# A change to a kernel

A Trainium2 kernel in raw Bass. Each change is traced through the code before it is run; then its result is given, and at the end why.

## The inputs

From the reference program:

~~~python
kernel_name = 'mk_conv_preact_d1_conv_nhwc768_8fdda3'
_drawn_inputs = setup_inputs
def setup_inputs(seed: int = 0):
    np.random.seed(seed)
    _w = jnp.asarray
    def _rec_inputs():
        import jax
        import jax.numpy as jnp
        _gk = jax.random.key(seed)
        x = 7.572e-06 + 1 * jax.random.normal(jax.random.fold_in(_gk, 1), (64, 14, 14, 768), jnp.float32)
        return x
    x = _rec_inputs()
    def _L0_conv_setup():
        import jax, jax.numpy as jnp
        import numpy as np
        B, H, W = (64, 14, 14)
        DIM, NH, LORA = (768, 12, 4)
        HD = DIM // NH
        key = jax.random.key(seed)
        ks = jax.random.split(key, 12)
        s = 0.02
        return {'x': jax.random.normal(ks[0], (B, H, W, DIM), dtype=jnp.float32), 'qkv_w': jax.random.normal(ks[1], (3 * DIM, DIM), dtype=jnp.float32) * s, 'qkv_b': jax.random.normal(ks[2], (3 * DIM,), dtype=jnp.float32) * s, 'proj_w': jax.random.normal(ks[3], (DIM, DIM), dtype=jnp.float32) * s, 'proj_b': jax.random.normal(ks[4], (DIM,), dtype=jnp.float32) * s, 'la_q': jax.random.normal(ks[5], (LORA, DIM), dtype=jnp.float32) * s, 'lb_q': jax.random.normal(ks[6], (DIM, LORA), dtype=jnp.float32) * s, 'la_v': jax.random.normal(ks[7], (LORA, DIM), dtype=jnp.float32) * s, 'lb_v': jax.random.normal(ks[8], (DIM, LORA), dtype=jnp.float32) * s, 'rel_pos_h': jax.random.normal(ks[9], (2 * H - 1, HD), dtype=jnp.float32) * s, 'rel_pos_w': jax.random.normal(ks[10], (2 * W - 1, HD), dtype=jnp.float32) * s}
    _L0_conv_all = _L0_conv_setup()
    _L0_conv_in = {k: v for k, v in _L0_conv_all.items() if k in ('qkv_w', 'qkv_b', 'proj_w', 'proj_b', 'la_q', 'lb_q', 'la_v', 'lb_v', 'rel_pos_h', 'rel_pos_w', )}
    del _L0_conv_all
    return {
        "x": x,
        "L0_conv_qkv_w": _L0_conv_in["qkv_w"],
        "L0_conv_qkv_b": _L0_conv_in["qkv_b"],
        "L0_conv_proj_w": _L0_conv_in["proj_w"],
        "L0_conv_proj_b": _L0_conv_in["proj_b"],
        "L0_conv_la_q": _L0_conv_in["la_q"],
        "L0_conv_lb_q": _L0_conv_in["lb_q"],
        "L0_conv_la_v": _L0_conv_in["la_v"],
        "L0_conv_lb_v": _L0_conv_in["lb_v"],
        "L0_conv_rel_pos_h": _L0_conv_in["rel_pos_h"],
        "L0_conv_rel_pos_w": _L0_conv_in["rel_pos_w"],
    }
def setup_inputs(seed=0):
    import zlib
    import numpy as np
    out = dict(_drawn_inputs(seed))
    spreads = {}
    factors = {'L0_conv_qkv_b': 5.121,
     'L0_conv_proj_b': 2.778,
     'L0_conv_la_q': 8.0,
     'L0_conv_lb_q': 8.0,
     'L0_conv_la_v': 8.0,
     'L0_conv_lb_v': 8.0,
     'L0_conv_rel_pos_h': 8.0,
     'L0_conv_rel_pos_w': 8.0}
    for name, (base, spread) in spreads.items():
        noise = np.random.default_rng([zlib.crc32(name.encode()), seed]).standard_normal(out[name].shape)
        drawn = base * np.exp(spread * noise) if base else spread * noise
        out[name] = jnp.asarray(drawn.astype(out[name].dtype))
    for name, factor in factors.items():
        out[name] = (out[name] * factor).astype(out[name].dtype)
    return out
~~~

## The kernel

This version passes the check below. Parts that the changes do not touch are left out, as marked.

~~~python
from contextlib import ExitStack
import concourse.bass as bass
from concourse import mybir
F32 = mybir.dt.float32
F16 = mybir.dt.float16
U32 = mybir.dt.uint32
ALU = mybir.AluOpType
ACT = mybir.ActivationFunctionType
AX = mybir.AxisListType
RMAX = bass.bass_isa.ReduceOp.max
B, H, W, C = 64, 14, 14, 768
NH, HD = 12, 64
LORA = 4
GROUPS = 32
EPS = 1e-5
PAIRS = B // 2
TOK = H * W
HALF = TOK // 2
NT = 2 * TOK
CT = C // 128
HP = NH // 2
GP = C // GROUPS // CT
SW = H * 2 * HP
RC = 3
RCH = (H + RC - 1) // RC
REL_ONE = 4096.0
REL_EXP = float(8.0 / REL_ONE)
SCALE = HD ** -0.5
PHASE1 = [("Q", 0, 0), ("S", 1, 5, 1), ("T", 1, 5, 0), ("N", 1, 5, 1), ("P", 1, 4, 1),
          ("Q", 0, 1), ("T", 1, 5, 1), ("P", 1, 5, 0), ("Q", 0, 2), ("P", 1, 5, 1),
          ("Q", 0, 3), ("Q", 0, 4), ("Y", 1, 0),
          ("Q", 0, 5), ("Y", 1, 1), ("Z", 1, 0), ("Y", 1, 2), ("Z", 1, 1), ("R", 0, 0), ("Y", 1, 3),
          ("Z", 1, 2), ("R", 0, 1), ("Y", 1, 4), ("Z", 1, 3), ("R", 0, 2), ("R", 0, 3),
          ("Y", 1, 5), ("Z", 1, 4), ("R", 0, 4), ("K", 0, 0), ("Z", 1, 5), ("V", 0, 0), ("S", 0, 0, 0),
          ("N", 0, 0, 0), ("VX", 0, 0)]
NEXT = {1: ([("X", -1, 0)], [("X", -1, 1)]), 2: ([("X", -1, 2)], [("X", -1, 3)]),
        3: ([("X", -1, 4), ("X", -1, 5), ("M", -1, 0)], [("G", -1, 0)]), 4: ([("G", -1, 1)], [("H", -1, 0)]),
        5: ([("H", -1, 1), ("H", -1, 2)], [])}
def phase2():
    out = []
    for hp in range(1, HP):
        h = hp - 1
        middle, end = NEXT[hp]
        out += [("K", 0, hp), ("S", 0, h, 1), ("T", 0, h, 0), ("N", 0, h, 1)]
        if h:
            out.append(("P", 0, h - 1, 1))
        out += [("V", 0, hp)] + middle + [("S", 0, hp, 0), ("T", 0, h, 1), ("N", 0, hp, 0), ("P", 0, h, 0),
                         ("VX", 0, hp)] + end
    return out
MIDDLE = PHASE1 + phase2()
FIRST = [s for s in MIDDLE if s[1] != 1]
LAST = [s for s in MIDDLE if s[1] != -1]
TAIL = [s for s in MIDDLE if s[1] == 1]
LEAD = [s for s in MIDDLE if s[1] == -1]
RING_KINDS = ("Q", "K", "V", "VX", "R", "Y", "Z", "X", "G")
RING_STEPS = [s for s in MIDDLE if s[0] in RING_KINDS]
PER_PAIR = {"Q": 6, "K": 6, "V": 6, "VX": 6, "R": RCH, "Y": 6, "Z": 6, "X": 6, "G": 2}
def ring_bank(step):
    n = RING_STEPS.index(step)
    return (n + (n >= RING_STEPS.index(("Q", 0, 2))) + (n >= RING_STEPS.index(("Q", 0, 4)))) % 3
def ring_before(order, before, n):
    bank = ring_bank(order[n])
    for s in reversed(order[:n]):
        if s[0] in RING_KINDS and ring_bank(s) == bank:
            return s, 0
    for s in reversed(before):
        if s[0] in RING_KINDS and ring_bank(s) == bank:
            return s, 1
    return None, 0
class Turn:
    def __init__(self, q, par, half):
        self.q, self.par, self.half = q, par, half
    def of(self, old):
        if old == 0:
            return self
        if self.par == 0:
            return Turn(self.q - old, 1, self.half - (1 if old == 1 else 0))
        return Turn(self.q - old, 0, self.half + (1 if old == -1 else 0))
def wait(eng, sem, per, q, k):
    if isinstance(q, int):
        if per * q + k > 0:
            eng.wait_ge(sem, per * q + k)
    else:
        eng.wait_ge(sem, q * per + k)
def walk(eng, steps, loop_pairs=PAIRS - 2):
    steps(LEAD, [], Turn(-1, 1, -1))
    steps(FIRST, LEAD, Turn(0, 0, 0))
    with eng.Fori(0, loop_pairs // 2) as it:
        steps(MIDDLE, MIDDLE, Turn(it * 2 + 1, 1, it))
        steps(MIDDLE, MIDDLE, Turn(it * 2 + 2, 0, it + 1))
    n = loop_pairs + 1
    steps(LAST, MIDDLE, Turn(n, n % 2, n // 2))
    steps(TAIL, LAST, Turn(n + 1, (n + 1) % 2, (n + 1) // 2))
def build(nc, x, qkv_w, qkv_b, proj_w, proj_b, la_q, lb_q, la_v, lb_v, rel_h, rel_w, out, pairs=PAIRS):
    V, A, T, G = nc.vector, nc.scalar, nc.tensor, nc.gpsimd
    with ExitStack() as keep:
        def sb(stack, name, shape, dt):
            return stack.enter_context(nc.sbuf_tensor(name, shape, dt))
        w_hi = sb(keep, "w_hi", [128, CT, 4 * C], F16)
        w_lo = sb(keep, "w_lo", [128, CT, 4 * C], F16)
        rt_hi = sb(keep, "rt_hi", [128, 2, H, 64], F16)
        rt_lo = sb(keep, "rt_lo", [128, 2, H, 64], F16)
        k_one = sb(keep, "k_one", [128, 2, 2, NT], F16)
        k_two = sb(keep, "k_two", [128, 2, 2, NT], F16)
        ident = sb(keep, "ident", [128, 128], F32)
        gmean = sb(keep, "gmean", [128, 128], F32)
        bias = sb(keep, "bias", [128, 24], F32)
        pw = sb(keep, "pw", [128, 5], F32)
        inv = sb(keep, "inv", [128, 5], F32)
        exp_scale = sb(keep, "exp_scale", [128, 1], F32)
        neg_scale = sb(keep, "neg_scale", [128, 1], F32)
        rel_scale = sb(keep, "rel_scale", [128, 1], F32)
        rel_hi_scale = sb(keep, "rel_hi_scale", [128, 1], F32)
        y_scale = sb(keep, "y_scale", [128, 1], F32)
        prepare(nc, locals())
        attend(nc, locals(), pairs)
    return nc
def prepare(nc, g):
    V, A, T, G, sb = g["V"], g["A"], g["T"], g["G"], g["sb"]
    w_hi, w_lo, rt_hi, rt_lo, k_one = g["w_hi"], g["w_lo"], g["rt_hi"], g["rt_lo"], g["k_one"]
    ident, gmean, bias, pw, inv = g["ident"], g["gmean"], g["bias"], g["pw"], g["inv"]
    NR = 2 * H - 1
    with ExitStack() as own:
# ... lines 124 to 136 left out
        ring = own.enter_context(nc.psum_tensor("prep_ring", [128, 4, 512], F32))
        lora_ps = own.enter_context(nc.psum_tensor("lora_ps", [128, 4, 512], F32))
        sem = lambda name: own.enter_context(nc.semaphore(name))
# ... lines 140 to 144 left out
        turned, hi_made, lo_made = sem("turned"), sem("hi_made"), sem("lo_made")
# ... lines 146 to 149 left out
        @block.sync
        def _(sp):
            for i, src in enumerate([g["qkv_w"][0:C], g["qkv_w"][C:2 * C], g["qkv_w"][2 * C:3 * C], g["proj_w"]]):
                sp.dma_start(stage[:, CT * i:CT * i + CT, :],
                             src.rearrange("(j p) c -> p j c", p=128)).then_inc(w_in[i], 16)
        @block.scalar
        def _(act):
            act.dma_start(la[:, 0, :], g["la_q"]).then_inc(small_in, 16)
            act.dma_start(la[:, 1, :], g["la_v"]).then_inc(small_in, 16)
            act.dma_start(lbT[:, 0, :], g["lb_q"].rearrange("c r -> r c"),
                          allow_slow_non_contiguous=True).then_inc(small_in, 16)
            act.dma_start(lbT[:, 1, :], g["lb_v"].rearrange("c r -> r c"),
                          allow_slow_non_contiguous=True).then_inc(small_in, 16)
            act.dma_start(bias[:, 0:18], g["qkv_b"].rearrange("(j p) -> p j", p=128),
                          allow_slow_non_contiguous=True).then_inc(small_in, 16)
            act.dma_start(bias[:, 18:24], g["proj_b"].rearrange("(j p) -> p j", p=128),
                          allow_slow_non_contiguous=True).then_inc(small_in, 16)
            for copy in range(2):
                act.dma_start(rel[:, 0, copy, :], g["rel_h"]).then_inc(small_in, 16)
                act.dma_start(rel[:, 1, copy, :], g["rel_w"]).then_inc(small_in, 16)
            act.wait_ge(scaled, 1)
            for n, (grp, t, j0) in enumerate(turns):
                act.wait_ge(turned, n + 1)
                A.activation(w_hi[:, t, 128 * j0:128 * j0 + 384], ring[:, n % 4, 0:384], ACT.Copy,
                             scale=inv[:, grp:grp + 1]).then_inc(hi_made, 1)
            act.wait_ge(rel_ps_done, 1)
            for ax in range(2):
                A.activation(rel16[:, 0, ax, :], lora_ps[:, ax, 0:TOK], ACT.Copy,
                             scale=inv[:, 4:5]).then_inc(rel_hi_made, 1)
        @block.gpsimd
        def _(pool):
            count = [0]
            def step(ins):
                count[0] += 1
                ins.then_inc(pool_step, 1)
                pool.wait_ge(pool_step, count[0])
            step(G.memset(ident[:, :], 0.0))
            step(G.affine_select(out=ident[:, :], in_=ident[:, :], compare_op=ALU.not_equal, fill=1.0, base=0,
                                 pattern=[[-1, 128]], channel_multiplier=1))
            step(G.memset(gmean[:, :], 1.0 / GP))
            view = gmean[:, :].rearrange("p (a b) -> p a b", b=GP)
            step(G.affine_select(out=view, in_=view, compare_op=ALU.is_ge, fill=0.0, base=0,
                                 pattern=[[-GP, 128 // GP], [0, GP]], channel_multiplier=1))
            step(G.affine_select(out=view, in_=view, compare_op=ALU.is_ge, fill=0.0, base=GP - 1,
                                 pattern=[[GP, 128 // GP], [0, GP]], channel_multiplier=-1))
            step(G.memset(pick[:, :, :], 0.0))
            step(G.affine_select(out=pick[:, :, :], in_=pick[:, :, :], compare_op=ALU.not_equal, fill=1.0,
                                 base=1 - H, pattern=[[-1, H], [1, H]], channel_multiplier=1))
            step(G.memset(onehot[:, :], 0.0))
            for quad in range(4):
                view = onehot[:, :].rearrange("p (h w) -> p h w", h=H)
                pattern = [[-1, H], [0, W]] if quad % 2 == 0 else [[0, H], [-1, W]]
                for part in range(2):
                    step(G.affine_select(out=view, in_=view, compare_op=ALU.not_equal, fill=REL_ONE,
                                         base=-(32 * quad + 16 * part), pattern=pattern, channel_multiplier=1))
            step(G.memset(mask[:, :], 0.0))
            for at in range(16, 128, 16):
                step(G.affine_select(out=mask[:, :], in_=mask[:, :], compare_op=ALU.is_ge,
                                     fill=float(at // 16 % 2), base=at - 1, pattern=[[0, 1]],
                                     channel_multiplier=-1))
            G.memset(mx[:, :], 0.0).then_inc(consts_made, 1)
            pool.wait_ge(maxima, 1)
            G.partition_all_reduce(top[:, :], mx[:, :], 128, RMAX).then_inc(reduced, 1)
            pool.wait_ge(reduced, 1)
            for slot in range(2):
                for image in range(2):
                    keys = slice(TOK * image, TOK * image + TOK)
                    step(G.tensor_copy(k_one[64:128, slot, 0, keys], onehot[64:128, :]))
                    step(G.tensor_copy(k_one[0:64, slot, 1, keys], onehot[0:64, :]))
        @block.vector
        def _(dve):
            count = [0]
            def step(ins):
                count[0] += 1
                ins.then_inc(dve_step, 1)
                dve.wait_ge(dve_step, count[0])
            V.memset(expo[:, :], 0x7F800000)
            V.memset(rt_hi[:, :, :, :], 0.0)
            step(V.memset(rt_lo[:, :, :, :], 0.0))
            for n, j in enumerate(lora_tiles):
                dve.wait_ge(w_in[j // CT], 16)
                dve.wait_ge(lora_done, n + 1)
                V.tensor_tensor(stage[:, j, :].rearrange("p (a c) -> p a c", a=2),
                                stage[:, j, :].rearrange("p (a c) -> p a c", a=2),
                                lora_ps[:, 2 * (n % 2):2 * (n % 2) + 2, 0:384], ALU.add).then_inc(merged, 1)
            dve.wait_ge(merged, 12)
            dve.wait_ge(consts_made, 1)
            dve.wait_ge(w_in[1], 16)
            dve.wait_ge(w_in[3], 16)
            dve.wait_ge(small_in, 16 * 10)
            for i in range(4):
                V.tensor_reduce(mx[:, i:i + 1], stage[:, CT * i:CT * i + CT, :], AX.XY, ALU.max,
                                apply_absolute_value=True)
                V.tensor_reduce(bmx[:, i:i + 1], bias[:, CT * i:CT * i + CT], AX.X, ALU.max,
                                apply_absolute_value=True)
            step(V.tensor_reduce(mx[0:NR, 4:5], rel[:, :, 0, :], AX.XY, ALU.max, apply_absolute_value=True))
            step(V.tensor_tensor(mx[:, 0:3], mx[:, 0:3], bmx[:, 0:3], ALU.max))
            V.tensor_scalar(mx[:, :], mx[:, :], 1e-30, None, ALU.max).then_inc(maxima, 1)
            dve.wait_ge(reduced, 1)
            step(V.tensor_tensor(pw[:, :].bitcast(U32), top[:, :].bitcast(U32), expo[:, :], ALU.bitwise_and))
            step(V.tensor_scalar(tmp[:, :], pw[:, 4:5], 0.125, None, ALU.mult))
            step(V.tensor_tensor(pw[:, 1:2], pw[:, 1:2], tmp[:, :], ALU.max))
            step(V.reciprocal(inv[:, :], pw[:, :]))
            for i in range(3):
                step(V.tensor_scalar(bias[:, CT * i:CT * i + CT], bias[:, CT * i:CT * i + CT],
                                     inv[:, i:i + 1], None, ALU.mult))
            step(V.scalar_tensor_tensor(g["exp_scale"][:, :], pw[:, 0:1], SCALE, pw[:, 1:2], ALU.mult, ALU.mult))
            step(V.tensor_scalar(g["neg_scale"][:, :], g["exp_scale"][:, :], -1.0, None, ALU.mult))
            step(V.scalar_tensor_tensor(g["rel_scale"][:, :], pw[:, 4:5], REL_EXP, inv[:, 1:2], ALU.mult, ALU.mult))
            step(V.tensor_tensor(g["rel_hi_scale"][:, :], g["rel_scale"][:, :], mask[:, :], ALU.mult))
            step(V.tensor_tensor(g["y_scale"][:, :], pw[:, 3:4], pw[:, 2:3], ALU.mult))
            V.tensor_copy(tmp[:, :], pw[:, 0:1]).then_inc(scaled, 1)
            for n, (grp, t, j0) in enumerate(turns):
                dve.wait_ge(hi_made, n + 1)
                V.scalar_tensor_tensor(w_lo[:, t, 128 * j0:128 * j0 + 384], ring[:, n % 4, 0:384],
                                       inv[:, grp:grp + 1], w_hi[:, t, 128 * j0:128 * j0 + 384],
                                       ALU.mult, ALU.subtract).then_inc(lo_made, 1)
            for ax in range(2):
                dve.wait_ge(rel_hi_made, ax + 1)
                V.scalar_tensor_tensor(rel16[:, 1, ax, :], lora_ps[:, ax, 0:TOK], inv[:, 4:5],
                                       rel16[:, 0, ax, :], ALU.mult, ALU.subtract).then_inc(rel_lo_made, 1)
            dve.wait_ge(rel_lo_made, 2)
            for part, table in enumerate((rt_hi, rt_lo)):
                for head in range(2):
                    for at in (32 * head, 32 * head + 16):
                        rows = slice(64 * head, 64 * head + 64)
                        V.tensor_copy(table[rows, :, :, at:at + H],
                                      rel16[rows, part, :, :].rearrange("p a (r k) -> p a r k", r=H))
        @block.tensor
        def _(pe):
            pe.wait_ge(small_in, 16 * 10)
            pe.wait_ge(pool_step, 7)
            for n, j in enumerate(lora_tiles):
                if n >= 2:
                    pe.wait_ge(merged, n - 1)
                which, jj = n // CT, n % CT
                for half in range(2):
                    last = T.matmul(lora_ps[:, 2 * (n % 2) + half, 0:384],
                                    lbT[:, which, 128 * jj:128 * jj + 128],
                                    la[:, which, 384 * half:384 * half + 384], start=True, stop=True)
                last.then_inc(lora_done, 1)
            pe.wait_ge(merged, 12)
            for ax in range(2):
                last = T.matmul(lora_ps[:, ax, 0:TOK], rel[:, ax, :, :].rearrange("r c d -> r (c d)"),
                                pick[:, :, :].rearrange("r a b -> r (a b)"), start=True, stop=True)
            last.then_inc(rel_ps_done, 1)
            pe.wait_ge(w_in[1], 16)
            pe.wait_ge(w_in[3], 16)
            for n, (grp, t, j0) in enumerate(turns):
                if n >= 4:
                    pe.wait_ge(lo_made, n - 3)
                for i in range(3):
                    if grp < 3:
                        src = stage[:, j0 + i, :].rearrange("p (a b) -> p b a", b=CT)[:, t, :]
                    else:
                        src = stage[:, j0 + i, 128 * t:128 * t + 128]
                    last = T.transpose(ring[:, n % 4, 128 * i:128 * i + 128], src, ident[:, :])
                last.then_inc(turned, 1)
def attend(nc, g, pairs):
    V, A, T, G, sb = g["V"], g["A"], g["T"], g["G"], g["sb"]
    w_hi, w_lo, rt_hi, rt_lo = g["w_hi"], g["w_lo"], g["rt_hi"], g["rt_lo"]
    k_one, k_two = g["k_one"], g["k_two"]
# ... lines 312 to 316 left out
    with ExitStack() as own:
        S = lambda name, shape, dt: sb(own, name, shape, dt)
        sem = lambda name: own.enter_context(nc.semaphore(name))
# ... lines 320 to 345 left out
        var_eps = S("var_eps", [128, 2], F32)
        rstd = S("rstd", [128, 2], F32)
        minus_half = S("minus_half", [128, 2], F32)
        ring = own.enter_context(nc.psum_tensor("ring", [128, 3, 512], F32))
        score = own.enter_context(nc.psum_tensor("score", [128, 2, 512], F32))
        pT = own.enter_context(nc.psum_tensor("pT", [128, 2, 512], F32))
        o_ps = own.enter_context(nc.psum_tensor("o_ps", [128, 512], F32))
        x_in = [sem("x_in0"), sem("x_in1")]
        y_out = [sem("y_out0"), sem("y_out1")]
        q_copied, rel_copied = sem("q_copied"), sem("rel_copied")
        y_sb_free = sem("y_sb_free")
        done = {k: sem(f"done_{k}") for k in RING_KINDS}
        read = {k: sem(f"read_{k}") for k in RING_KINDS}
        hi_made = {k: sem(f"hi_made_{k}") for k in ("Q", "K", "VX", "R")}
        scores_done, neg_max_made, exps_done, probs_ready = (
            sem("scores_done"), sem("neg_max_made"), sem("exps_done"), sem("probs_ready"))
        pT_done, pT_hi_made, pT_lo_made = sem("pT_done"), sem("pT_hi_made"), sem("pT_lo_made")
        pv_done, o_hi_made, o_lo_made = sem("pv_done"), sem("o_hi_made"), sem("o_lo_made")
        row_max_made, row_inv_made = sem("row_max_made"), sem("row_inv_made")
        minus_half_made = sem("minus_half_made")
        stats_made, dev_made, rstd_made = sem("stats_made"), sem("dev_made"), sem("rstd_made")
        group_in, normed, xn_hi_made, xn_lo_made = sem("group_in"), sem("normed"), sem("xn_hi_made"), sem("xn_lo_made")
        block = own.enter_context(nc.Block())
        @block.sync
        def _(sp):
            def load(turn):
                q = turn.q
                if not (isinstance(q, int) and q < 2):
                    wait(sp, read["Z"], 6, q - 2, 6)
                sp.dma_start(x_sb[:, turn.par], x_rows[q]).then_inc(x_in[turn.par], 16)
            def store(turn, m):
                wait(sp, read["Z"], 6, turn.q, m + 1)
                sp.dma_start(out_rows[turn.q][:, :, 128 * m:128 * m + 128],
                             y_sb[:, m % 2]).then_inc(y_out[m % 2], 16)
            def copy_q_hi(turn):
                wait(sp, hi_made["Q"], 6, turn.q, 6)
                sp.dma_start(q_two[64:128, 0], q_one[0:64, 0]).then_inc(q_copied, 16)
                sp.dma_start(q_two[0:64, 1], q_one[64:128, 1]).then_inc(q_copied, 16)
            def copy_rel(turn):
                wait(sp, read["R"], RCH, turn.q, RCH)
                for head in range(2):
                    for ax in range(2):
                        at = 64 * (1 - head) + 32 * ax
                        sp.dma_start(q_one[at:at + 32, head],
                                     rel_sb[64 * ax + 32 * head:64 * ax + 32 * head + 32]).then_inc(rel_copied, 16)
            def steps(order, before, turn):
                if order not in (LEAD, TAIL):
                    copy_q_hi(turn)
                if order not in (LEAD, FIRST):
                    for m in range(5):
                        store(turn.of(1), m)
                if order not in (LEAD, TAIL):
                    copy_rel(turn)
                if order not in (LEAD, FIRST):
                    store(turn.of(1), 5)
                if order not in (LAST, TAIL):
                    load(turn.of(-1))
                if order is not LEAD and order is not TAIL:
                    if order is not FIRST:
                        for slot in range(2):
                            wait(sp, y_out[slot], 48, turn.q, 0)
                    sp.sem_inc(y_sb_free, 1)
            walk(sp, steps, pairs - 2)
            for slot in range(2):
                sp.wait_ge(y_out[slot], 16 * 3 * pairs)
        @block.tensor
        def _(pe):
            def steps(order, before, turn):
                for n, step in enumerate(order):
                    kind, old, k = step[:3]
                    t = turn.of(old)
                    if kind in RING_KINDS:
                        bank = ring_bank(step)
                        s, ago = ring_before(order, before, n)
                        if s is not None:
                            wait(pe, read[s[0]], PER_PAIR[s[0]], turn.q - ago - s[1], s[2] + 1)
                    if kind in ("Q", "K", "V"):
                        j = CT * "QKV".index(kind) + k
                        for c in range(CT):
                            if kind == "Q" and k == 0 and c % 2 == 0:
                                wait(pe, xn_lo_made, 3, t.q, c // 2 + 1)
                            for part, (w, xx) in enumerate(((w_hi, xn_hi), (w_hi, xn_lo), (w_lo, xn_hi))):
                                last = T.matmul(ring[:, bank, 0:NT], w[:, c, 128 * j:128 * j + 128],
# ... lines 429 to 431 left out
                    elif kind == "VX":
                        wait(pe, read["V"], 6, t.q, k + 1)
                        for i in range(4):
                            last = T.transpose(ring[0:HALF, bank, 128 * i:128 * i + 128],
                                               vT[:, k % 2, HALF * i:HALF * i + HALF], ident[:, :])
                        last.then_inc(done[kind], 1)
                    elif kind == "R":
                        if k == 0:
                            wait(pe, read["Q"], 6, t.q, 6)
                        T.matmul(ring[:, bank, 0:2], w_hi[:, 0, 0:128], w_hi[:, 0, 0:2], start=True, stop=True)
                        for i, row in enumerate(range(RC * k, min(RC * k + RC, H))):
                            for part, (tab, qq) in enumerate(((rt_hi, q_one), (rt_hi, q_two), (rt_lo, q_one))):
                                for ax in range(2):
                                    for head in range(2):
                                        rows = slice(64 * head, 64 * head + 64)
                                        to = slice(64 * ax + 32 * head, 64 * ax + 32 * head + 32)
                                        grid = qq[rows, head].rearrange("p a (b h w) -> p (a b) h w", b=2, h=H)
                                        mov = grid[:, :, row, :] if ax == 0 else grid[:, :, :, row]
                                        last = T.matmul(ring[to, bank, SW * i:SW * i + SW],
                                                        tab[rows, ax, row, 32 * head:32 * head + 32], mov,
                                                        start=(part == 0), stop=(part == 2))
                        last.then_inc(done[kind], 1)
                    elif kind == "S":
                        unit = 2 * k + step[3]
                        if unit == 0:
                            wait(pe, q_copied, 32, t.q, 32)
                            wait(pe, rel_copied, 64, t.q, 64)
                        wait(pe, read["K"], 6, t.q, k + 1)
                        wait(pe, exps_done, 12, t.q, unit)
                        c0 = TOK * step[3]
                        keys = slice(c0, c0 + TOK)
                        for half in range(2):
                            qs = slice(c0 + HALF * half, c0 + HALF * half + HALF)
                            to = slice(TOK * half, TOK * half + TOK)
                            for part, (qq, kk) in enumerate(((q_one, k_one), (q_two, k_two))):
                                for head in range(2):
                                    last = T.matmul(score[0:HALF, head, to], qq[:, head, k, qs],
                                                    kk[:, k % 2, head, keys], start=(part == 0), stop=(part == 1))
                        last.then_inc(scores_done, 1)
                    elif kind == "T":
                        unit = 2 * k + step[3]
                        wait(pe, probs_ready, 12, t.q, unit + 1)
                        wait(pe, pT_lo_made, 12, t.q, unit)
                        for head in range(2):
                            for kh in range(2):
# ... lines 477 to 482 left out
                    elif kind == "P":
                        unit = 2 * k + step[3]
                        wait(pe, pT_lo_made, 12, t.q, unit + 1)
                        wait(pe, read["VX"], 6, t.q, k + 1)
                        if step[3] == 0:
                            wait(pe, o_lo_made, 6, t.q, k)
                        c0 = TOK * step[3]
                        for kh in range(2):
# ... lines 491 to 497 left out
                    elif kind == "Y":
                        if k == 0:
                            wait(pe, o_lo_made, 6, t.q, 6)
                        j = 3 * CT + k
                        for c in range(HP):
# ... lines 503 to 506 left out
                    elif kind == "Z":
                        wait(pe, read["Y"], 6, t.q, k + 1)
                        for i in range(4):
                            last = T.transpose(ring[0:HALF, bank, 128 * i:128 * i + 128],
                                               yT[:, k % 2, HALF * i:HALF * i + HALF], ident[:, :])
                        last.then_inc(done[kind], 1)
                    elif kind == "X":
                        if k == 0:
                            wait(pe, x_in[t.par], 16, t.half, 16)
                        for i in range(4):
                            src = x_sb[:, t.par, i, :].rearrange("p (a b) -> p b a", b=CT)[:, k, :]
                            last = T.transpose(ring[:, bank, HALF * i:HALF * i + HALF], src, ident[0:HALF, 0:HALF])
                        last.then_inc(done[kind], 1)
                    elif kind == "G":
                        wait(pe, group_in, 2, t.q, k + 1)
                        src = mean_var[:, :, 0] if k == 0 else spread[:, :]
                        T.matmul(ring[:, bank, 0:2], gmean[:, :], src, start=True, stop=True).then_inc(done[kind], 1)
            walk(pe, steps, pairs - 2)
        @block.scalar
        def _(act):
            def steps(order, before, turn):
                for step in order:
                    kind, old, k = step[:3]
                    t = turn.of(old)
                    bank = ring_bank(step) if kind in RING_KINDS else 0
                    if kind in ("Q", "K"):
                        wait(act, done[kind], 6, t.q, k + 1)
                        j = CT * "QK".index(kind) + k
                        for head in range(2):
                            rows = slice(64 * head, 64 * head + 64)
                            to = q_one[rows, head, k, :] if kind == "Q" else k_one[rows, k % 2, head, :]
                            last = A.activation(to, ring[rows, bank, 0:NT], ACT.Identity, bias=bias[rows, j:j + 1])
                        last.then_inc(hi_made[kind], 1)
                    elif kind == "V":
                        wait(act, done[kind], 6, t.q, k + 1)
                        A.activation(vT[:, k % 2, :], ring[:, bank, 0:NT], ACT.Copy).then_inc(read["V"], 1)
                    elif kind == "VX":
                        wait(act, done[kind], 6, t.q, k + 1)
                        if not (order is FIRST and k < 2):
                            wait(act, pv_done, 12, t.q, 2 * k - 2)
                        A.activation(v_hi[:, k % 2].rearrange("p a b -> p (a b)"), ring[0:HALF, bank, :],
                                     ACT.Copy).then_inc(hi_made[kind], 1)
                    elif kind == "R":
                        wait(act, done[kind], RCH, t.q, k + 1)
                        wait(act, read["R"], RCH, t.q, max(k - 1, 0))
                        n = SW * min(RC, H - RC * k)
                        A.activation(rel_part[:, k % 2, 0:n], ring[:, bank, 0:n], ACT.Copy,
                                     scale=rel_hi_scale[:, :]).then_inc(hi_made[kind], 1)
                    elif kind == "N":
                        unit = 2 * k + step[3]
                        wait(act, neg_max_made, 12, t.q, unit + 1)
                        for i in range(4):
                            head, half = i // 2, i % 2
                            last = A.activation(prob[:, step[3], head, half, :],
                                                score[0:HALF, head, TOK * half:TOK * half + TOK], ACT.Exp,
                                                bias=neg_max[:, step[3], i:i + 1], scale=exp_scale[0:HALF, :],
                                                accum_out=row_sum[:, step[3], i:i + 1])
                        last.then_inc(exps_done, 1)
                    elif kind == "T":
                        unit = 2 * k + step[3]
                        wait(act, pT_done, 12, t.q, unit + 1)
                        if not (order is FIRST and unit < 2):
                            wait(act, pv_done, 12, t.q, unit - 1)
                        A.activation(pT_hi[:, step[3]], pT[0:HALF, :, 0:2 * TOK], ACT.Copy).then_inc(pT_hi_made, 1)
                    elif kind == "P" and step[3] == 1:
                        wait(act, pv_done, 12, t.q, 2 * k + 2)
                        A.activation(o_hi[:, k, :], o_ps[:, 0:NT], ACT.Identity,
                                     bias=bias[:, 2 * CT + k:2 * CT + k + 1]).then_inc(o_hi_made, 1)
                    elif kind == "Y":
                        wait(act, done[kind], 6, t.q, k + 1)
                        if k >= 2:
                            wait(act, done["Z"], 6, t.q, k - 1)
                        A.activation(yT[:, k % 2, :], ring[:, bank, 0:NT], ACT.Identity,
                                     bias=bias[:, 3 * CT + k:3 * CT + k + 1],
                                     scale=y_scale[:, :]).then_inc(read["Y"], 1)
                    elif kind == "X":
                        wait(act, done[kind], 6, t.q, k + 1)
                        if k == 0:
                            wait(act, xn_lo_made, 3, t.q, 0)
                        A.activation(xT[:, k, :], ring[:, bank, 0:NT], ACT.Copy).then_inc(read["X"], 1)
                    elif kind == "H":
                        wait(act, normed, 3, t.q, k + 1)
                        two = slice(2 * k, 2 * k + 2)
                        A.activation(xn_hi[:, t.par, two], xT[:, two, :], ACT.Copy).then_inc(xn_hi_made, 1)
            walk(act, steps, pairs - 2)
        @block.gpsimd
        def _(pool):
            def steps(order, before, turn):
                for step in order:
                    if step[0] == "G" and step[2] == 1:
                        t = turn.of(step[1])
                        wait(pool, read["G"], 2, t.q, 2)
                        G.tensor_tensor(rstd[:, :], var_eps[:, :], minus_half[:, :], ALU.pow).then_inc(rstd_made, 1)
                    elif step[0] == "H":
                        t = turn.of(step[1])
                        wait(pool, xn_hi_made, 3, t.q, step[2] + 1)
                        two = slice(2 * step[2], 2 * step[2] + 2)
                        G.tensor_tensor(xn_lo[:, t.par, two], xT[:, two, :], xn_hi[:, t.par, two],
                                        ALU.subtract).then_inc(xn_lo_made, 1)
            G.memset(minus_half[:, :], -0.5).then_inc(minus_half_made, 1)
            pool.wait_ge(minus_half_made, 1)
            walk(pool, steps, pairs - 2)
        @block.vector
        def _(dve):
            def steps(order, before, turn):
                for n, step in enumerate(order):
                    kind, old, k = step[:3]
                    t = turn.of(old)
                    bank = ring_bank(step) if kind in RING_KINDS else 0
                    if kind in ("Q", "K"):
                        wait(dve, hi_made[kind], 6, t.q, k + 1)
                        j = CT * "QK".index(kind) + k
                        for head in range(2):
                            rows = slice(64 * head, 64 * head + 64)
                            other = slice(64 - 64 * head, 128 - 64 * head)
                            if kind == "Q":
                                hi, lo = q_one[rows, head, k, :], q_two[rows, head, k, :]
                            else:
                                hi, lo = k_one[rows, k % 2, head, :], k_two[other, k % 2, head, :]
                                V.tensor_copy(k_two[rows, k % 2, head, :], hi)
                            last = V.scalar_tensor_tensor(lo, ring[rows, bank, 0:NT], bias[rows, j:j + 1], hi,
                                                          ALU.add, ALU.subtract)
                        last.then_inc(read[kind], 1)
                    elif kind == "VX":
                        wait(dve, hi_made[kind], 6, t.q, k + 1)
                        V.tensor_tensor(v_lo[:, k % 2].rearrange("p a b -> p (a b)"), ring[0:HALF, bank, :],
                                        v_hi[:, k % 2].rearrange("p a b -> p (a b)"),
                                        ALU.subtract).then_inc(read[kind], 1)
                    elif kind == "R":
                        wait(dve, hi_made[kind], RCH, t.q, k + 1)
                        n_rows = min(RC, H - RC * k)
                        for ax in range(2):
# ... lines 639 to 650 left out
                    elif kind == "S":
                        unit = 2 * k + step[3]
                        wait(dve, scores_done, 12, t.q, unit + 1)
                        V.tensor_reduce(row_max[:, step[3], :],
                                        score[0:HALF, :, 0:2 * TOK].rearrange("p a (b k) -> p a b k", b=2),
                                        AX.X, ALU.max).then_inc(row_max_made, 1)
                        wait(dve, row_max_made, 12, t.q, unit + 1)
                        V.tensor_scalar(neg_max[:, step[3], :], row_max[:, step[3], :], neg_scale[0:HALF, :], None,
                                        ALU.mult).then_inc(neg_max_made, 1)
                    elif kind == "N":
                        unit = 2 * k + step[3]
                        wait(dve, exps_done, 12, t.q, unit + 1)
                        V.reciprocal(row_inv[:, step[3], :], row_sum[:, step[3], :]).then_inc(row_inv_made, 1)
                        wait(dve, row_inv_made, 12, t.q, unit + 1)
                        for i in range(4):
                            pr = prob[:, step[3], i // 2, i % 2, :]
                            last = V.tensor_scalar(pr, pr, row_inv[:, step[3], i:i + 1], None, ALU.mult)
                        last.then_inc(probs_ready, 1)
                    elif kind == "T":
                        unit = 2 * k + step[3]
                        wait(dve, pT_hi_made, 12, t.q, unit + 1)
                        V.tensor_tensor(pT_lo[:, step[3]], pT[0:HALF, :, 0:2 * TOK], pT_hi[:, step[3]],
                                        ALU.subtract).then_inc(pT_lo_made, 1)
# ... lines 674 to 697 left out
                        V.tensor_copy(mean[:, :], ring[:, bank, 0:2]).then_inc(read["G"], 1)
# ... lines 699 to 706 left out
                        V.tensor_scalar(var_eps[:, :], ring[:, bank, 0:2], EPS, None, ALU.add).then_inc(read["G"], 1)
                    elif kind == "H":
                        if k == 0:
                            wait(dve, rstd_made, 1, t.q, 1)
                        for image in range(2):
                            part = xT[:, 2 * k:2 * k + 2, TOK * image:TOK * image + TOK]
                            last = V.tensor_scalar(part, part, mean[:, image:image + 1], rstd[:, image:image + 1],
                                                   ALU.subtract, ALU.mult)
                        last.then_inc(normed, 1)
            walk(dve, steps, pairs - 2)
_INS = ["x", "L0_conv_qkv_w", "L0_conv_qkv_b", "L0_conv_proj_w", "L0_conv_proj_b", "L0_conv_la_q",
        "L0_conv_lb_q", "L0_conv_la_v", "L0_conv_lb_v", "L0_conv_rel_pos_h", "L0_conv_rel_pos_w"]
def kernel(**inputs):
    import numpy as np
    import concourse.bacc as bacc
    from concourse.bass_utils import run_bass_kernel_spmd
    nc = bacc.Bacc("TRN2", target_bir_lowering=False, num_devices=1)
    arrays, args = {}, []
    for name in _INS:
        a = np.ascontiguousarray(inputs[name])
        arrays[f"in_{name}"] = a
        args.append(nc.dram_tensor(f"in_{name}", a.shape, mybir.dt.from_np(a.dtype), kind="ExternalInput").ap())
    args.append(nc.dram_tensor("out_0", (B, H, W, C), F32, kind="ExternalOutput").ap())
    build(nc, *args)
    r = run_bass_kernel_spmd(nc, [arrays], core_ids=[0])
    return r.results[0]["out_0"]
~~~

## The check

Each version is built for the chip and then run in the instruction-level simulator with its race detector on. The run must end, and the outputs must be finite and agree with the reference within bounds. A version can fail by a data race, a semaphore race, a deadlock, NaN or inf, wrong values, a read of memory that it has not written, or a refusal by the build. The simulator fills memory that was never written with NaN and refuses most reads of bytes that still belong to an earlier tile.

## Change 1, to the kernel above

~~~diff
--- before.py
+++ after.py
@@ -33,25 +33,39 @@
           ("Z", 1, 2), ("R", 0, 1), ("Y", 1, 4), ("Z", 1, 3), ("R", 0, 2), ("R", 0, 3),
           ("Y", 1, 5), ("Z", 1, 4), ("R", 0, 4), ("K", 0, 0), ("Z", 1, 5), ("V", 0, 0), ("S", 0, 0, 0),
           ("N", 0, 0, 0), ("VX", 0, 0)]
-NEXT = {1: ([("X", -1, 0)], [("X", -1, 1)]), 2: ([("X", -1, 2)], [("X", -1, 3)]),
-        3: ([("X", -1, 4), ("X", -1, 5), ("M", -1, 0)], [("G", -1, 0)]), 4: ([("G", -1, 1)], [("H", -1, 0)]),
-        5: ([("H", -1, 1), ("H", -1, 2)], [])}
-def phase2():
+NEXT = {
+    "pe": [("", "X0 X1", "", "X2"),
+            ("", "X3 X4", "", "X5"),
+            ("", "G0", "", "G1"),
+            ("", "", "", ""),
+            ("", "", "", "")],
+    "act": [("", "X0 X1", "", "X2"),
+            ("", "X3 X4", "", "X5"),
+            ("", "", "", ""),
+            ("", "H0", "", ""),
+            ("H1", "", "", "H2")],
+    "dve": [("", "", "X0 X1", "X2"),
+            ("", "", "X3 X4", "X5 M0"),
+            ("", "G0", "", "G1"),
+            ("H0", "", "H1", ""),
+            ("", "", "H2", "")],
+}
+def phase2(engine):
     out = []
     for hp in range(1, HP):
         h = hp - 1
-        middle, end = NEXT[hp]
-        out += [("K", 0, hp), ("S", 0, h, 1), ("T", 0, h, 0), ("N", 0, h, 1)]
+        next_pair = [[(s[0], -1, int(s[1])) for s in part.split()] for part in NEXT[engine][h]]
+        big, scores = ("K", 0, hp), ("S", 0, h, 1)
+        out += [scores, big] if engine == "dve" else [big, scores]
+        out += [("T", 0, h, 0), ("N", 0, h, 1)] + next_pair[0]
         if h:
             out.append(("P", 0, h - 1, 1))
-        out += [("V", 0, hp)] + middle + [("S", 0, hp, 0), ("T", 0, h, 1), ("N", 0, hp, 0), ("P", 0, h, 0),
-                         ("VX", 0, hp)] + end
+        out += [("V", 0, hp)] + next_pair[1] + [("S", 0, hp, 0), ("T", 0, h, 1), ("N", 0, hp, 0)] + next_pair[2]
+        out += [("P", 0, h, 0), ("VX", 0, hp)] + next_pair[3]
     return out
-MIDDLE = PHASE1 + phase2()
-FIRST = [s for s in MIDDLE if s[1] != 1]
-LAST = [s for s in MIDDLE if s[1] != -1]
-TAIL = [s for s in MIDDLE if s[1] == 1]
-LEAD = [s for s in MIDDLE if s[1] == -1]
+MIDDLE = PHASE1 + phase2("pe")
+ACT_ORDER = PHASE1 + phase2("act")
+DVE_ORDER = [PHASE1[1], PHASE1[0]] + PHASE1[2:] + phase2("dve")
 RING_KINDS = ("Q", "K", "V", "VX", "R", "Y", "Z", "X", "G")
 RING_STEPS = [s for s in MIDDLE if s[0] in RING_KINDS]
 PER_PAIR = {"Q": 6, "K": 6, "V": 6, "VX": 6, "R": RCH, "Y": 6, "Z": 6, "X": 6, "G": 2}
@@ -82,15 +96,19 @@
             eng.wait_ge(sem, per * q + k)
     else:
         eng.wait_ge(sem, q * per + k)
-def walk(eng, steps, loop_pairs=PAIRS - 2):
-    steps(LEAD, [], Turn(-1, 1, -1))
-    steps(FIRST, LEAD, Turn(0, 0, 0))
+def walk(eng, steps, middle, loop_pairs):
+    first = [s for s in middle if s[1] != 1]
+    last = [s for s in middle if s[1] != -1]
+    lead = [s for s in middle if s[1] == -1]
+    tail = [s for s in middle if s[1] == 1]
+    steps("lead", lead, [], Turn(-1, 1, -1))
+    steps("first", first, lead, Turn(0, 0, 0))
     with eng.Fori(0, loop_pairs // 2) as it:
-        steps(MIDDLE, MIDDLE, Turn(it * 2 + 1, 1, it))
-        steps(MIDDLE, MIDDLE, Turn(it * 2 + 2, 0, it + 1))
+        steps("loop", middle, middle, Turn(it * 2 + 1, 1, it))
+        steps("loop", middle, middle, Turn(it * 2 + 2, 0, it + 1))
     n = loop_pairs + 1
-    steps(LAST, MIDDLE, Turn(n, n % 2, n // 2))
-    steps(TAIL, LAST, Turn(n + 1, (n + 1) % 2, (n + 1) // 2))
+    steps("last", last, middle, Turn(n, n % 2, n // 2))
+    steps("tail", tail, last, Turn(n + 1, (n + 1) % 2, (n + 1) // 2))
 def build(nc, x, qkv_w, qkv_b, proj_w, proj_b, la_q, lb_q, la_v, lb_v, rel_h, rel_w, out, pairs=PAIRS):
     V, A, T, G = nc.vector, nc.scalar, nc.tensor, nc.gpsimd
     with ExitStack() as keep:
@@ -352,7 +370,7 @@
         o_ps = own.enter_context(nc.psum_tensor("o_ps", [128, 512], F32))
         x_in = [sem("x_in0"), sem("x_in1")]
         y_out = [sem("y_out0"), sem("y_out1")]
-        q_copied, rel_copied = sem("q_copied"), sem("rel_copied")
+        q_copied, rel_copied, k_copied = sem("q_copied"), sem("rel_copied"), sem("k_copied")
         y_sb_free = sem("y_sb_free")
         done = {k: sem(f"done_{k}") for k in RING_KINDS}
         read = {k: sem(f"read_{k}") for k in RING_KINDS}
@@ -388,29 +406,37 @@
                         at = 64 * (1 - head) + 32 * ax
                         sp.dma_start(q_one[at:at + 32, head],
                                      rel_sb[64 * ax + 32 * head:64 * ax + 32 * head + 32]).then_inc(rel_copied, 16)
-            def steps(order, before, turn):
-                if order not in (LEAD, TAIL):
+            def copy_k_hi(turn, k):
+                wait(sp, hi_made["K"], 6, turn.q, k + 1)
+                for head in range(2):
+                    rows = slice(64 * head, 64 * head + 64)
+                    sp.dma_start(k_two[rows, k % 2, head], k_one[rows, k % 2, head]).then_inc(k_copied, 16)
+            def steps(phase, order, before, turn):
+                if phase not in ("lead", "tail"):
                     copy_q_hi(turn)
-                if order not in (LEAD, FIRST):
+                if phase not in ("lead", "first"):
                     for m in range(5):
                         store(turn.of(1), m)
-                if order not in (LEAD, TAIL):
+                if phase not in ("lead", "tail"):
                     copy_rel(turn)
-                if order not in (LEAD, FIRST):
+                    copy_k_hi(turn, 0)
+                if phase not in ("lead", "first"):
                     store(turn.of(1), 5)
-                if order not in (LAST, TAIL):
+                if phase not in ("last", "tail"):
                     load(turn.of(-1))
-                if order is not LEAD and order is not TAIL:
-                    if order is not FIRST:
+                if phase not in ("lead", "tail"):
+                    if phase != "first":
                         for slot in range(2):
                             wait(sp, y_out[slot], 48, turn.q, 0)
                     sp.sem_inc(y_sb_free, 1)
-            walk(sp, steps, pairs - 2)
+                    for k in range(1, HP):
+                        copy_k_hi(turn, k)
+            walk(sp, steps, MIDDLE, pairs - 2)
             for slot in range(2):
                 sp.wait_ge(y_out[slot], 16 * 3 * pairs)
         @block.tensor
         def _(pe):
-            def steps(order, before, turn):
+            def steps(phase, order, before, turn):
                 for n, step in enumerate(order):
                     kind, old, k = step[:3]
                     t = turn.of(old)
@@ -457,6 +483,7 @@
                             wait(pe, q_copied, 32, t.q, 32)
                             wait(pe, rel_copied, 64, t.q, 64)
                         wait(pe, read["K"], 6, t.q, k + 1)
+                        wait(pe, k_copied, 192, t.q, 32 * k + 32)
                         wait(pe, exps_done, 12, t.q, unit)
                         c0 = TOK * step[3]
                         keys = slice(c0, c0 + TOK)
@@ -521,10 +548,10 @@
                         wait(pe, group_in, 2, t.q, k + 1)
                         src = mean_var[:, :, 0] if k == 0 else spread[:, :]
                         T.matmul(ring[:, bank, 0:2], gmean[:, :], src, start=True, stop=True).then_inc(done[kind], 1)
-            walk(pe, steps, pairs - 2)
+            walk(pe, steps, MIDDLE, pairs - 2)
         @block.scalar
         def _(act):
-            def steps(order, before, turn):
+            def steps(phase, order, before, turn):
                 for step in order:
                     kind, old, k = step[:3]
                     t = turn.of(old)
@@ -542,7 +569,7 @@
                         A.activation(vT[:, k % 2, :], ring[:, bank, 0:NT], ACT.Copy).then_inc(read["V"], 1)
                     elif kind == "VX":
                         wait(act, done[kind], 6, t.q, k + 1)
-                        if not (order is FIRST and k < 2):
+                        if not (phase == "first" and k < 2):
                             wait(act, pv_done, 12, t.q, 2 * k - 2)
                         A.activation(v_hi[:, k % 2].rearrange("p a b -> p (a b)"), ring[0:HALF, bank, :],
                                      ACT.Copy).then_inc(hi_made[kind], 1)
@@ -565,7 +592,7 @@
                     elif kind == "T":
                         unit = 2 * k + step[3]
                         wait(act, pT_done, 12, t.q, unit + 1)
-                        if not (order is FIRST and unit < 2):
+                        if not (phase == "first" and unit < 2):
                             wait(act, pv_done, 12, t.q, unit - 1)
                         A.activation(pT_hi[:, step[3]], pT[0:HALF, :, 0:2 * TOK], ACT.Copy).then_inc(pT_hi_made, 1)
                     elif kind == "P" and step[3] == 1:
@@ -588,10 +615,10 @@
                         wait(act, normed, 3, t.q, k + 1)
                         two = slice(2 * k, 2 * k + 2)
                         A.activation(xn_hi[:, t.par, two], xT[:, two, :], ACT.Copy).then_inc(xn_hi_made, 1)
-            walk(act, steps, pairs - 2)
+            walk(act, steps, ACT_ORDER, pairs - 2)
         @block.gpsimd
         def _(pool):
-            def steps(order, before, turn):
+            def steps(phase, order, before, turn):
                 for step in order:
                     if step[0] == "G" and step[2] == 1:
                         t = turn.of(step[1])
@@ -605,10 +632,10 @@
                                         ALU.subtract).then_inc(xn_lo_made, 1)
             G.memset(minus_half[:, :], -0.5).then_inc(minus_half_made, 1)
             pool.wait_ge(minus_half_made, 1)
-            walk(pool, steps, pairs - 2)
+            walk(pool, steps, ACT_ORDER, pairs - 2)
         @block.vector
         def _(dve):
-            def steps(order, before, turn):
+            def steps(phase, order, before, turn):
                 for n, step in enumerate(order):
                     kind, old, k = step[:3]
                     t = turn.of(old)
@@ -623,7 +650,6 @@
                                 hi, lo = q_one[rows, head, k, :], q_two[rows, head, k, :]
                             else:
                                 hi, lo = k_one[rows, k % 2, head, :], k_two[other, k % 2, head, :]
-                                V.tensor_copy(k_two[rows, k % 2, head, :], hi)
                             last = V.scalar_tensor_tensor(lo, ring[rows, bank, 0:NT], bias[rows, j:j + 1], hi,
                                                           ALU.add, ALU.subtract)
                         last.then_inc(read[kind], 1)
@@ -713,7 +739,7 @@
                             last = V.tensor_scalar(part, part, mean[:, image:image + 1], rstd[:, image:image + 1],
                                                    ALU.subtract, ALU.mult)
                         last.then_inc(normed, 1)
-            walk(dve, steps, pairs - 2)
+            walk(dve, steps, DVE_ORDER, pairs - 2)
 _INS = ["x", "L0_conv_qkv_w", "L0_conv_qkv_b", "L0_conv_proj_w", "L0_conv_proj_b", "L0_conv_la_q",
         "L0_conv_lb_q", "L0_conv_la_v", "L0_conv_lb_v", "L0_conv_rel_pos_h", "L0_conv_rel_pos_w"]
 def kernel(**inputs):
~~~

### Trace

1. The hunks, in order:
 - `NEXT`/`phase2`: one table per engine ("pe", "act", "dve"). `phase2(engine)` has four insertion points. DVE takes `S(h,1)` before `K(hp)`.
 - `MIDDLE`, `ACT_ORDER`, `DVE_ORDER`: three orders. The global FIRST/LAST/LEAD/TAIL lists go. `ring_bank` still counts over the PE order.
 - `walk`: derives lead/first/last/tail from its `middle` argument and passes a phase string.
 - New semaphore `k_copied`.
 - Sync: `copy_k_hi` does two DMAs per k, `k_one[rows, k % 2, head]` to `k_two[rows, k % 2, head]`. k=0 goes after `copy_rel`, k=1..5 after `sem_inc(y_sb_free)`.
 - PE: `S` also waits `k_copied` at 192q + 32k + 32.
 - ACT: `order is FIRST` becomes `phase == "first"`; it walks `ACT_ORDER`.
 - Pool: walks `ACT_ORDER`.
 - DVE: `V.tensor_copy(k_two[rows...], hi)` goes; it walks `DVE_ORDER`.

2. Is the replaced copy complete and the same data? Head 0 copies partitions 0..63 of `k_one[., slot, 0]`, head 1 copies 64..127 of `k_one[., slot, 1]`, both F16 with NT = 392 columns. These are the bytes that the removed `tensor_copy` wrote. DVE still writes only `k_two[other, ...]`, the opposite partitions. A DMA may access SBUF on both sides. No overlap here.

3. Does the DMA overwrite `k_two` while an old `S` reads it? `copy_k_hi` for k waits `hi_made["K"]` at 6q + k + 1, which ACT posts after `done["K"]`. PE issues `K(2)` after `K(1), S(0,1)` of the first phase 2 trip, so `done` for k=2 follows both `S(0,*)` matmuls; the Trainium skill's TensorE page says matmuls start and complete in program order. For k=0 of the next pair, `S` of k=4 lies a whole pair segment earlier. For k=1, `("S", 1, 5, 1)` is at the head of PHASE1, before `("K", 0, 1)`. The slot is free each time.

4. Does ACT overwrite `k_one` while the DMA still reads it? ACT's K(2) waits `done["K"]`, PE's `K(2)` follows `S(0,0)`, and `S(0,0)` waited `k_copied` ≥ 32. Closed by the new wait.

5. Can increments of DMA k+1 fill the wait for k? The two DMAs of one k add 32 and six k add 192, so for q=0, k=1 the threshold is 64. `copy_k_hi` for k=2 needs `hi_made["K"]` ≥ 3, hence PE's `K(2)`, which stands after `S(1,0)` in the same queue. `S(1,0)` has by then passed 64, so k=2 cannot contribute to it. `S(1,1)` asks for the same 64, already reached. For pair 1, k=0 the threshold is 224, with 192 all from pair 0. The counts agree.

6. Can the sync queue cycle? `copy_k_hi(turn, 0)` sits before `store(..., 5)`. It needs `K(0,0)` on PE, which precedes `("Z", 1, 5)`. Then `store 5`, `load`, the `y_out` waits and the `y_sb_free` increment follow, all ahead of the k=1 copy. `X0` of phase 2 needs the load already issued. No cycle among these.

7. Do the ring banks still close? PHASE1 has Q6 + Y6 + Z6 + R5 + K, V, VX = 26 ring steps. Phase 2 has 15 plus X6 and G2 = 23. That makes 49, and with the two skips 51, a multiple of 3, so the next pair starts on bank 0. `ring_before` searches the PE lists, and PE walks `MIDDLE`. Reader engines look up banks by tuple in `RING_STEPS`, and all their tuples occur there. Closed.

8. Does DVE taking `S` before `K` stall? `S(0,1)` waits `scores_done`, which PE posts after `K(1)` and `exps_done` ≥ 1. That exps comes from ACT's `N(0,0)`, at the end of PHASE1. Neither needs DVE's `K(1)` read. DVE's swapped `S(1,5,1)` is likewise independent of Q0. Sound.

9. Does each engine's order still contain every kind that engine handles?
 - PE: handles X and G; table "pe" has X0..X5, G0, G1. H and M have no PE branch.
 - ACT: handles X and H; table "act" has X0..X5, H0..H2. ACT has no G branch.
 - DVE: table "dve" has X0..X5, M0, G0, G1, H0..H2.
 - Pool: walks `ACT_ORDER`, and its body tests `if step[0] == "G" and step[2] == 1:` and `elif step[0] == "H":`.
 
 For Pool, does `ACT_ORDER` hold `("G", -1, 1)`? The third row of "act" is `("", "", "", "")`, the fourth holds only H0, the fifth H1 and H2. PHASE1 has no G. So the G branch is never taken in any phase.

10. The consequence. The G branch holds `G.tensor_tensor(rstd..., ALU.pow).then_inc(rstd_made, 1)`, the printed increment of `rstd_made`. The Pool block is printed in full. Part of the DVE branches is left out, but the previous count of one per pair against `wait(dve, rstd_made, 1, t.q, 1)` leaves no place for a second increment there.

11. Run the lead phase. `Turn(-1, 1, -1).of(-1)` has par 1, so it gives q = 0, par 0. Sync loads x. PE transposes X0..X5 and does G0 and G1. ACT copies X0..X5 and then waits `normed` ≥ 1 for H0. Pool's lead list is H0, H1, H2, and it waits `xn_hi_made` ≥ 1. DVE does the statistics, posts `read["G"]` twice, and at H0 waits `rstd_made` ≥ 1. The value is 0 and stays 0. `normed` is never posted, so ACT never posts `xn_hi_made`, Pool never posts `xn_lo_made`, PE stops at its first Q on `xn_lo_made` ≥ 1, and sync stops at `hi_made["Q"]` ≥ 6.

12. Could something else fail earlier in the lead phase? The PE ring waits there use `ring_before` on the lead list, and X0 waits `x_in[0]` ≥ 16. The preparation block is unchanged. DVE stops before it reads `rstd`, so unwritten bytes are not read. The new DMAs are never reached. Nothing printed fails earlier.

13. Weighing: the K copy is ordered by `k_copied`, and the reordering of S and K is sound. The certain fault, on every schedule, is that Pool walks an order without G1, so `rstd_made` is never incremented and the first normalisation on DVE waits for ever. The forecast is a hang in the lead phase.

Verdict before the run: it deadlocks (chance of passing: 2 in 100).

### Result

The version deadlocked.

~~~text
DeadlockException: Deadlock detected!
simulate(): machine quiescent with 70 timeline(s) still parked — deadlock:
  core 0 I-1044: parked on SemWait { wait: SyncWait { sync_type: semaphore, id: 168, ant_name: Some("xn_lo_made"), wait_mode: sem_ge_imm, wait_value: Some(1), wait_reg: None }, receive_overhead_ns: 29 }
  core 0 I-1063: parked on Devic
~~~

## Trying a fix

Steps 9 to 11 found it. I-1044 waits for `xn_lo_made` to reach 1, which step 11 places on PE's first Q; the record of I-1063 is cut. Pool needs an order that holds `("G", -1, 1)` before the three H steps: `DVE_ORDER` does, and `ACT_ORDER` stays unchanged for ACT.

~~~diff
--- before.py
+++ after.py
@@ -633,5 +633,5 @@
             G.memset(minus_half[:, :], -0.5).then_inc(minus_half_made, 1)
             pool.wait_ge(minus_half_made, 1)
-            walk(pool, steps, ACT_ORDER, pairs - 2)
+            walk(pool, steps, DVE_ORDER, pairs - 2)
         @block.vector
         def _(dve):
~~~

With `DVE_ORDER` Pool performs one G1 and then H0, H1, H2 per pair, so `rstd_made` counts one per pair and `xn_lo_made` three. Pool acts on no other step. Fresh exposure: everything past the lead phase, above all the DMA copies into `k_two`. S(0,1) may see K(1)'s increments early, but S(0,0) has already waited for the 32 it counts. The left-out statistics lines on DVE remain a moderate risk. Chance of passing: 85 in 100.

The patched version passed the check.

The run confirms that the patched version completes and agrees with the reference in the simulator, with its race detector on; it was not run on a chip. The patch cures the fault: Pool again emits the `rstd_made` increment. It gives up nothing of the change, since Pool has branches for G1 and H alone. The K copy and the swapped S and K passed with it, though no run tested either alone.

## Why change 1 failed

The deciding rule comes from the code: a wait needs an increment that some engine executes, and here the one for `rstd_made` stands in a branch that Pool reaches only if its walked order holds G1. Before the change Pool walked `MIDDLE`, whose `NEXT` held `("G", -1, 1)` ahead of the H steps, so one shared list served both the wait and the increment. A chip would hang too, since the one printed increment of `rstd_made` stands in a branch that the failing version's Pool walk never takes.

The trace in hindsight. Step 9 decided it, by matching Pool's branches against `ACT_ORDER`.

One slip in step 11: "Pool's lead list is H0, H1, H2". The list has nine entries, X0 to X5 and then H0 to H2; Pool has no branch for X, so the outcome stands.

Step 5 leaves out `S(0,1)`, which asks for 32 again after `K(1)`, so the k=1 copies may already have added to the count. That is safe: PE passed 32 at `S(0,0)`, ahead of `K(1)`, so those increments are ordered after the ones counted.

The recounts hold: 26 + 23 = 49 ring steps, 51 with the skips, and `k_copied` thresholds of 32, 64 and 224.

Steps 10, 11 and 12 rest partly on DVE lines left out. The failing run stopped before the K copy; the patched version includes it and the swapped S and K, and passed.

To carry over. When one shared step list is split into per-engine lists, check for every engine's walk that each step its body acts on still occurs in the list it is given, as often as the waits count it and ahead of the steps that need it, above all where an engine borrows another engine's list.
